# A change to a kernel

A Trainium2 kernel in raw Bass. Each change is traced through the code before it is run; then its result is given, and at the end why.

## The inputs

From the reference program:

~~~python
kernel_name = 'mk_adaln_d1_jaxref_r4_e1a56e'
~~~

The reference program's inputs, by name, type and shape:

~~~text
L0_attn_x: float32 [4, 2048, 256]
L0_attn_w_qkv: float32 [256, 768]
L0_attn_w_proj: float32 [256, 256]
L0_attn_b_proj: float32 [256]
L0_ffn_gate_w: float32 [8, 256]
L0_ffn_w_gate: float32 [8, 256, 352]
L0_ffn_w_up: float32 [8, 256, 352]
L0_ffn_w_down: float32 [8, 352, 256]
L0_ffn_sw_gate: float32 [256, 704]
L0_ffn_sw_up: float32 [256, 704]
L0_ffn_sw_down: float32 [704, 256]
L0_c: float32 [4, 256]
L0_wmod: float32 [256, 1536]
~~~

## The kernel

This version passes the check below. Parts that the changes do not touch are left out, as marked.

~~~python
from contextlib import ExitStack
import numpy as np
import concourse.bass as bass
from concourse import mybir
F32 = mybir.dt.float32
BF16 = mybir.dt.bfloat16
U32 = mybir.dt.uint32
ALU = mybir.AluOpType
ACT = mybir.ActivationFunctionType
AX = mybir.AxisListType
ds = bass.ds
P = 128
B, S, D = 4, 2048, 256
DC = D // P
H, HD = 16, 16
HALF = HD // 2
ST = 512
TPS = ST // P
SPB = S // ST
# ... lines 20 to 29 left out
SCALE = HD ** -0.5
# ... lines 31 to 38 left out
NST = B * SPB
# ... lines 40 to 42 left out
def rope_tables():
    inv = (np.float32(1.0) / np.float32(10000.0) ** (np.arange(0, HD, 2, dtype=np.float32) / np.float32(HD))).astype(np.float32)
    t = np.arange(S, dtype=np.float32)[:, None] * inv[None, :]
    cos, sin = np.cos(t).astype(np.float32), np.sin(t).astype(np.float32)
    def tiled(a):
        return np.ascontiguousarray(a.reshape(NT, P, HD).transpose(1, 0, 2))
    return tiled(np.concatenate([cos, cos], 1)), tiled(np.concatenate([-sin, sin], 1))
def block_kernel(nc, x, w_qkv, w_proj, b_proj, gate_w, w_gate, w_up, w_down, sw_gate, sw_up, sw_down,
# ... lines 51 to 63 left out
    qk_dram = nc.dram_tensor("qk_parts", (GROUPS, 2, 3, HG * HD, S), BF16, kind="Internal").ap()
    v_dram = nc.dram_tensor("v_ones", (GROUPS * S, HG * VW), F32, kind="Internal").ap()
    o_dram = nc.dram_tensor("attn_out", (GROUPS * S, HG * HD), F32, kind="Internal").ap()
    x1_dram = nc.dram_tensor("x_mid", (B * S, D), F32, kind="Internal").ap()
    h2_dram = nc.dram_tensor("h2_t", (B * SPB * P, DC * ST), F32, kind="Internal").ap()
    rows_dram = nc.dram_tensor("expert_rows", (E * REGION, D), F32, kind="Internal").ap()
    made_dram = nc.dram_tensor("expert_made", (NB * ST, D), F32, kind="Internal").ap()
    with ExitStack() as whole:
        def keep(name, shape, dt):
            return whole.enter_context(nc.sbuf_tensor(name, shape, dt))
        C = dict(
            ident=keep("ident", [P, P], F32), ident_b=keep("ident_b", [P, P], BF16),
# ... lines 76 to 79 left out
            which=keep("which_all", [P, NST * TOPK, TPS], F32),
            rank=keep("rank_all", [P, NST * TOPK, TPS], F32),
            weight=keep("weight_all", [P, NST * TPS, TOPK], F32),
            count=keep("count", [P, E], F32),
            made_at=keep("made_at", [P, NST * TOPK, TPS], U32),
# ... lines 85 to 93 left out
def setup_stage(nc, C, ident_dram, cond, wmod, gate_w):
    with ExitStack() as ctx:
        def sb(name, shape, dt=F32):
            return ctx.enter_context(nc.sbuf_tensor(name, shape, dt))
        def sem(name):
            return ctx.enter_context(nc.semaphore(name))
# ... lines 100 to 120 left out
        products = sem("su_products")
        ident, ident_b, mod_t = C["ident"], C["ident_b"], C["mod_t"]
# ... lines 123 to 125 left out
        def _(sp):
            sp.dma_start(c_row[:, :], cond).then_inc(loaded, 16)
            sp.dma_start(ident[:, :], ident_dram).then_inc(loaded, 16)
# ... lines 129 to 131 left out
        def _(act):
# ... lines 133 to 135 left out
        def _(v):
            v.wait_ge(exp_done, 1)
            v.tensor_scalar(c_den[:, :], c_exp[:, :], 1.0, None, ALU.add).then_inc(dve, 1)
# ... lines 139 to 142 left out
            v.tensor_copy(ident_b[:, :], ident[:, :])
# ... lines 144 to 149 left out
            v.wait_ge(products, 1)
# ... lines 151 to 153 left out
            v.tensor_scalar(m, m, 1.0, None, ALU.add)
            v.wait_ge(products, 2)
# ... lines 156 to 162 left out
            for b in range(B):
                v.scalar_tensor_tensor(C["ga"][:, b, :], sign[:, b, 0, :], -1.0, mag[:, b, 0, :], ALU.add, ALU.mult)
                for half in range(2):
                    v.scalar_tensor_tensor(C["gb"][:, 2 * b + half, :], sign[:, b, 1, :], -1.0, mag[:, b, 1, :],
                                           ALU.add, ALU.mult)
            v.wait_ge(products, 3)
            v.tensor_copy(C["sb"][:, :, :], ps_g[:, :, 0, :])
            v.tensor_scalar(C["cb"][:, :, :], ps_g[:, :, 1, :], 1.0, None, ALU.add)
        @block.tensor
        def _(pe):
            pe.wait_ge(loaded, 16 * loads)
            pe.wait_ge(dve, 3)
            for c in range(DC):
                pe.transpose(ps_gw[:, c, :], gw_row[:, c * P:(c + 1) * P], ident[0:E, 0:E])
            for c in range(DC):
                last = pe.transpose(ps_t[:, c, :], c_silu[:, c * P:(c + 1) * P], ident[0:B, 0:B])
# ... lines 179 to 184 left out
            last.then_inc(products, 1)
            for pair in ((GA, GB), (SB_, CB)):
# ... lines 187 to 190 left out
                        for c in range(DC):
                            last = pe.matmul(ps_g[:, b, i, :], c_rep[:, c * B + b, :], wmod_sb[:, c, g * D:(g + 1) * D],
                                             start=(c == 0), stop=(c == DC - 1))
                last.then_inc(products, 1)
# ... lines 195 to 201 stand in the diff
        def ps(name, shape, dt=F32):
            return ctx.enter_context(nc.psum_tensor(name, shape, dt))
        def sem(name):
            return ctx.enter_context(nc.semaphore(name))
        ident, mod_t = C["ident"], C["mod_t"]
        cos = sb("cos", [P, NT, HD])
        sin = sb("sin", [P, NT, HD])
        wqkv = sb("wqkv", [P, DC, 3 * D])
        x_in = sb("x_in", [P, 2, TPS, D])
        stats = sb("stats", [P, TPS, 6])
        mv = sb("mv", [P, TPS, 2])
        var = sb("var", [P, TPS])
        rstd = sb("rstd", [P, TPS])
# ... lines 215 to 224 stand in the diff
        ps_qk = ps("ps_qk", [P, 2, QK])
        ps_v = ps("ps_v", [P, 2, QK])
        ps_x = ps("ps_x", [P, 2, QC, P])
        held = sem("p1_held")
# ... lines 229 to 240 left out
        v_done = sem("p1_v")
        rope_done = sem("p1_rope")
        sum_done = sem("p1_sum")
        turned = sem("p1_turned")
# ... lines 245 to 247 left out
        part3 = sem("p1_part3")
        qk_stored = [sem(f"p1_qk_stored{i}") for i in range(2)]
        v_stored = [sem(f"p1_v_stored{i}") for i in range(2)]
        QK_DMAS, V_DMAS = 2 * QC, GPB
# ... lines 252 to 258 stand in the diff
            def body(b, last_batch):
# ... lines 260 to 266 stand in the diff
                        row = b * (GPB * S) + (hg * S + s * ST)
# ... lines 268 to 274 stand in the diff
                            g = b * GPB + (hc * 2 + half)
                            dst = qk_dram[ds(g, 1), side, :, :, s * ST:(s + 1) * ST]
                            sp.dma_start(dst.rearrange("o n r t -> r (o n) t"),
                                         parts[half * 64:half * 64 + 64, slot, :, c, :]) \
                                .then_inc(qk_stored[slot], 16)
# ... lines 280 to 286 stand in the diff
            with sp.Fori(0, B - 1) as b:
                body(b, False)
            body(B - 1, True)
            for slot in range(2):
                sp.wait_ge(qk_stored[slot], 16 * QK_DMAS * (NST // 2 + 1))
                sp.wait_ge(v_stored[slot], 16 * V_DMAS * (NST // 2 + 1))
        @block.gpsimd
        def _(pool):
            pool.memset(v_out[:, :, :, :, :].rearrange("p a t h w -> p (a t h w)"), 0.0).then_inc(pool_own, 1)
            pool.wait_ge(pool_own, 1)
# ... lines 297 to 304 stand in the diff
                pool.tensor_scalar(var[:, :], mv[:, :, 1], EPS, None, ALU.add).then_inc(pool_own, 1)
                pool.wait_ge(pool_own, u + 3)
# ... lines 307 to 340 stand in the diff
                for t in range(TPS):
                    last = v.bn_stats(stats[:, t, :], x_in[:, slot, t, :])
                last.then_inc(dve_own, 1)
                v.wait_ge(dve_own, u + 1)
                stand_alone(v, held)
                for t in range(TPS):
                    last = v.bn_aggr(mv[:, t, :], stats[:, t, :])
                last.then_inc(stat_done, 1)
            def normalise(u, slot):
                v.wait_ge(rstd_done, u + 1)
                for t in range(TPS):
                    ins = v.tensor_scalar(xn[:, slot, t, :], x_in[:, slot, t, :], mv[:, t, 0:1], rstd[:, t:t + 1],
                                          ALU.subtract, ALU.mult)
                    ins.then_inc(xn_done, 1)
                v.wait_ge(xn_done, (u + 1) * TPS)
                v.sem_inc(x_read, 1)
            def rope(u, t, tile):
                n = u * TPS + t
# ... lines 359 to 366 stand in the diff
                                sin[:, tile, 0:HALF].unsqueeze(1).to_broadcast([P, G, HALF]), ALU.mult)
                v.tensor_tensor(s[:, :, HALF:HD], src[:, :, 0:HALF],
                                sin[:, tile, HALF:HD].unsqueeze(1).to_broadcast([P, G, HALF]), ALU.mult) \
                    .then_inc(rope_done, 1)
            def leave(u, t, slot):
# ... lines 372 to 402 stand in the diff
            act.sem_inc(v_done, 2)
            def modulate(u, slot, b):
                for c in range(DC):
                    act.wait_ge(ht_turned, u * DC + (c + 1))
                    stand_alone(act, held)
                    act.activation(h_t[:, slot, c, :], ps_ht[:, c, :], ACT.Identity,
                                   bias=mod_t[:, M_SA + c, ds(b, 1)], scale=mod_t[:, M_CA + c, ds(b, 1)]) \
                        .then_inc(ht_done, 1)
            def take_v(u, t, slot, turn):
                if t == 0:
                    act.wait_ge(v_stored[slot], turn * (16 * V_DMAS))
                act.wait_ge(qk_done, u * TPS + (t + 1))
                act.activation(v_out[:, slot, t, :, 0:HD],
                               ps_v[:, t % 2, 0:D].rearrange("p (h d) -> p h d", d=HD), ACT.Copy).then_inc(v_done, 1)
# ... lines 417 to 455 stand in the diff
                    for t in range(TPS):
                        if c == 0:
                            pe.wait_ge(xn_done, u * TPS + (t + 1))
                        last = pe.transpose(ps_ht[:, c, t * P:(t + 1) * P], xn[:, slot, t, c * P:(c + 1) * P], ident[:, :])
                    last.then_inc(ht_turned, 1)
            def products(u, t, slot):
                n = u * TPS + t
                if t == 0:
                    pe.wait_ge(ht_done, u * DC + (DC + 2))
                pe.wait_ge(rope_done, n + 1)
                pe.wait_ge(v_done, n + 1)
                for c in range(DC):
                    pe.matmul(ps_qk[:, t % 2, :], h_t[:, slot, c, t * P:(t + 1) * P], wqkv[:, c, 0:QK],
                              start=(c == 0), stop=(c == DC - 1))
                for c in range(DC):
                    last = pe.matmul(ps_v[:, t % 2, 0:D], h_t[:, slot, c, t * P:(t + 1) * P], wqkv[:, c, QK:3 * D],
                                     start=(c == 0), stop=(c == DC - 1))
# ... lines 473 to 501 stand in the diff
    POSITIONS = [(qt, kc) for qt in reversed(range(NQ)) for kc in range(TPS * (qt + 1))]
    NPOS = len(POSITIONS)
    STEPS = 2 * NPOS
    LAST_OF = [u for u, (qt, kc) in enumerate(POSITIONS) if kc == TPS * (qt + 1) - 1]
    LATE = TPS * (NQ - 1)
    PIECES = [(kt, qi, h) for kt in reversed(range(NQ)) for qi in reversed(range(TPS * kt, NT)) for h in range(HG)]
    LATE_END = 1 + max(i for i, (kt, qi, h) in enumerate(PIECES) if qi >= LATE)
    LATE_LAG = 8
    ITEMS = ["turn rest"] + PIECES[:LATE_END + LATE_LAG] + ["turn late"] + PIECES[LATE_END + LATE_LAG:]
    NITEM = len(ITEMS)
    COUNT = ((HG * TPS, LATE, TPS), (HG * LATE, 0, LATE))
# ... lines 513 to 537 stand in the diff
        def ps(name, shape, dt=F32):
            return ctx.enter_context(nc.psum_tensor(name, shape, dt))
        def sem(name):
            return ctx.enter_context(nc.semaphore(name))
        ident, ident_b = C["ident"], C["ident_b"]
# ... lines 543 to 555 left out
        o_out = sb("o_out", [P, 2, TPS * HG, HD])
# ... lines 557 to 563 left out
        qk_in = [[sem(f"p2_in{s}_{r}") for r in range(NQ)] for s in range(2)]
# ... lines 565 to 573 left out
        max_in = [[sem(f"p2_max{s}_{l}") for l in range(2)] for s in range(2)]
# ... lines 575 to 581 left out
        def _(sp):
            def load_region(g, slot, r):
                cols = slice(r * ST, (r + 1) * ST)
                for stack, side, which in ((k_st, 1, KPART), (q_st, 0, QPART)):
                    for i, part in enumerate(which):
                        sp.dma_start(stack[i * HD:(i + 1) * HD, slot, :, cols],
                                     qk_dram[ds(g, 1), side, part, :, cols].rearrange("o (h d) t -> d (o h) t", d=HD)) \
# ... lines 589 to 607 left out
            def body(it, par, loads, maxima):
                g = it * 2 + par
                store_max(g, par, 1)
                for k in range(NQ):
                    if k == 2 and maxima:
                        store_max(g + 1, 1 - par, 0)
                    if loads:
                        sp.wait_ge(scored, g * STEPS + 2 * (LAST_OF[k] + 1))
                        load_region(g + 2, par, NQ - 1 - k)
                    store_o(g, k)
                if loads:
                    sp.wait_ge(pv_done, g * NPOS + (NPOS + PSLOTS))
                    load_v(g + 2, par)
# ... lines 621 to 627 left out
            with sp.Fori(0, GROUPS // 2 - 1) as it:
# ... lines 629 to 635 left out
        def _(pool):
# ... lines 637 to 647 left out
        def _(act):
            act.sem_inc(exp_done, 2)
            act.sem_inc(o_copied, 1)
            def copy_o(g, k):
                act.wait_ge(pv_done, g * NPOS + (LAST_OF[k] + 1 + PSLOTS))
                act.wait_ge(o_turned, g * NQ + (k + 1))
                act.activation(o_t[:, k % 2, :], ps_o[:, :], ACT.Copy).then_inc(o_copied, 1)
            with act.Fori(0, GROUPS) as g:
                for u, (qt, kc) in enumerate(POSITIONS):
                    j = max(0, kc - TPS * qt)
                    for pair in range(2):
                        act.wait_ge(scored, g * STEPS + (2 * u + pair + 1))
                        if pair == 0:
                            act.wait_ge(pv_done, g * NPOS + (u + 1))
# ... lines 662 to 667 left out
        def _(v):
# ... lines 669 to 671 left out
            def piece(gm, what, count):
                kt, qi, h = what
                w = min(ST, (qi + 1) * P - kt * ST)
                dst = piece_late[:, h * TPS + qi - LATE, kt:kt + 1] if qi >= LATE else \
                    piece_rest[:, h * LATE + qi, kt:kt + 1]
# ... lines 677 to 691 left out
            def item(gm, i, base, stored):
                count_slot[0] = (i + 1) % 2
                what = ITEMS[i]
                if what == "turn rest":
# ... lines 696 to 698 left out
                elif what == "turn late":
# ... lines 700 to 706 left out
            def divide(g, k):
                v.wait_ge(o_turned, g * NQ + (k + 1 + 2))
                flat = ps_t[:, :, :].rearrange("p t (h w) -> p (t h) w", w=VW)
                v.reciprocal(o_inv[:, k % 2, :], flat[:, :, HD]).then_inc(inv_own, 1)
                v.wait_ge(inv_own, g * NQ + (k + 1))
                v.wait_ge(o_stored[k % 2], g * (16 * NQ // 2) + 16 * (k // 2 + 1))
                v.tensor_tensor(o_out[:, k % 2, :, :], flat[:, :, 0:HD],
                                o_inv[:, k % 2, :].unsqueeze(2).to_broadcast([P, TPS * HG, HD]), ALU.mult) \
                    .then_inc(o_done, 1)
            def body(it, par, maxima):
                g = it * 2 + par
                base = g * NITEM + (NITEM - 1)
                stored = ((max_in[par][0], (it + 1) * (16 * MAX_DMAS)),
                          (max_in[1 - par][1], (it + 1) * (16 * MAX_DMAS)))
                for u in range(NPOS):
# ... lines 722 to 726 left out
                if maxima:
                    negate(g + 1, 1, base + NITEM)
                divide(g, NQ - 1)
            for i in range(1, NITEM):
                item(0, i, -1, (None, None))
            negate(0, 1, NITEM - 1)
            with v.Fori(0, GROUPS // 2 - 1) as it:
# ... lines 734 to 738 left out
        def _(pe):
# ... lines 740 to 742 left out
            def item(gm, i, base, slot, turn):
                bank = (i + 1) % 2
                what = ITEMS[i]
                pe.wait_ge(m_taken, base + i + 1)
                if isinstance(what, str):
                    l = 1 if what == "turn rest" else 0
                    pe.wait_ge(max_own, (gm - l) * 2 + (l + 1))
                    stand_alone(pe, held)
                    pe.transpose(ps_m[0:COUNT[l][0], bank, 0:P], nmax[l][:, :], ident[:, :]).then_inc(m_done, 1)
                    return
                kt, qi, h = what
                if i == 1 or ITEMS[i - 1][0] != kt:
                    pe.wait_ge(qk_in[slot][kt], turn * (16 * LOADS))
                w = min(ST, (qi + 1) * P - kt * ST)
                diag = kt == qi // TPS
                last = pe.matmul(ps_m[:, bank, 0:w], q_st[0:ROWS, slot, h, qi * P:(qi + 1) * P],
                                 k_st[0:ROWS, slot, h, kt * ST:kt * ST + w], start=True, stop=not diag)
# ... lines 760 to 762 left out
            def scores(g, u, slot, pair):
                qt, kc = POSITIONS[u]
                diag = kc >= TPS * qt
                j = max(0, kc - TPS * qt)
                pe.wait_ge(exp_done, g * STEPS + (2 * u + pair + 1))
                for hh in range(2):
                    h = 2 * pair + hh
                    last = pe.matmul(ps_s[:, pair, hh, j * P:ST],
                                     k_st[0:ROWS + MROWS, slot, h, kc * P:(kc + 1) * P],
                                     q_st[0:ROWS + MROWS, slot, h, qt * ST + j * P:(qt + 1) * ST],
# ... lines 773 to 777 left out
            def values(g, u, slot, pair):
                qt, kc = POSITIONS[u]
                j = max(0, kc - TPS * qt)
                if kc == 0:
                    pe.wait_ge(o_copied, g * NQ + (NQ - 1 - qt + 1))
                pe.wait_ge(exp_done, g * STEPS + (2 * u + pair + 1 + 2))
                for h in (2 * pair, 2 * pair + 1):
                    last = pe.matmul(ps_o[h * VW:(h + 1) * VW, j * P:ST], vs[:, slot, kc, h * VW:(h + 1) * VW],
                                     probs[:, u % PSLOTS, h, j * P:ST], start=(kc == 0),
                                     stop=(kc == TPS * (qt + 1) - 1), skip_group_check=True)
                if pair == 1:
                    last.then_inc(pv_done, 1)
            def turn_o(g, k):
                pe.wait_ge(o_copied, g * NQ + (k + 1 + 1))
                pe.wait_ge(o_done, g * NQ + (k + 1))
                for t in range(TPS):
                    last = pe.transpose(ps_t[:, t, :], o_t[:, k % 2, t * P:(t + 1) * P], ident[:, :])
                last.then_inc(o_turned, 1)
            def body(it, par, maxima):
                g = it * 2 + par
                base = g * NITEM + (NITEM - 1)
                credits = 1 if par else 0
                for u, (qt, kc) in enumerate(POSITIONS):
                    if u == 0:
# ... lines 802 to 817 stand in the diff
                        turn_o(g, LAST_OF.index(u - 2))
                turn_o(g, NQ - 1)
            for i in range(1, NITEM):
                item(0, i, -1, 0, 1)
            pe.wait_ge(max_in[0][0], 16 * MAX_DMAS)
            for pair in range(2):
                scores(0, 0, 0, pair)
            with pe.Fori(0, GROUPS // 2 - 1) as it:
# ... lines 826 to 829 left out
def middle_stage(nc, C, o_dram, x_flat, w_proj, b_proj, iota_dram, x1_dram, h2_dram,
                 rows_dram):
    FIRST, LAST = -4, NST
    RSLOTS = 4
    def steps_of(run, engine):
        def within(u):
            return lambda k: 0 <= u + k < NST
        for u in range(FIRST, SPB):
            run(u // SPB, u % SPB, within(u))
        with engine.Fori(1, B - 1) as b:
            for s in range(SPB):
                run(b, s, lambda k: True)
        for u in range((B - 1) * SPB, LAST + 1):
            run(u // SPB, u % SPB, within(u))
    with ExitStack() as ctx:
        def sb(name, shape, dt=F32):
            return ctx.enter_context(nc.sbuf_tensor(name, shape, dt))
        def ps(name, shape, dt=F32):
            return ctx.enter_context(nc.psum_tensor(name, shape, dt))
        def sem(name):
            return ctx.enter_context(nc.semaphore(name))
        ident, ga, gate_t, sb_row, cb_row = (C[k] for k in ("ident", "ga", "gate_t", "sb", "cb"))
# ... lines 852 to 913 left out
        turned = sem("p3_turned")
# ... lines 915 to 936 left out
        def _(sp):
# ... lines 938 to 940 left out
            def load(u, slot, b, part):
                sp.wait_ge(o_read, u + 1)
                sp.wait_ge(xb_done, u + 1)
                for hg in range(GPB):
                    sp.dma_start(o_in[:, slot, :, hg * HG * HD:(hg + 1) * HG * HD],
                                 o_dram[ds(b * (GPB * S) + (hg * S + part * ST), ST), :]
                                 .rearrange("(t p) d -> p t d", p=P)).then_inc(in_done[slot], 16)
                sp.dma_start(x_in[:, slot, :, :], x_flat[ds(u * ST, ST), :].rearrange("(t p) d -> p t d", p=P)) \
                    .then_inc(in_done[slot], 16)
            def run(b, s, has):
                u = b * SPB + s
                if has(4):
                    load(u + 4, s % 2, b + 1, s)
                if has(2):
                    sp.wait_ge(x1_done, u + 3)
                    sp.dma_start(x1_dram[ds((u + 2) * ST, ST), :].rearrange("(t p) d -> p t d", p=P), x1[:, s % 2, :, :]) \
                        .then_inc(x1_stored[s % 2], 16)
                if has(1):
                    sp.wait_ge(h2_done, u * DC + (2 * DC + 2))
                    sp.dma_start(h2_dram[ds((u + 1) * P, P), :], h2[:, (s + 1) % 2, :, :].rearrange("p c t -> p (c t)")) \
                        .then_inc(h2_stored[(s + 1) % 2], 16)
# ... lines 962 to 964 left out
            steps_of(run, sp)
            for slot in range(2):
                sp.wait_ge(x1_stored[slot], 16 * (NST // 2 + 1))
                sp.wait_ge(h2_stored[slot], 16 * (NST // 2 + 1))
        @block.gpsimd
        def _(pool):
# ... lines 971 to 993 left out
            def run(b, s, has):
                u = b * SPB + s
                slot = s % 2
                turn = b * 2 + (s // 2 + 2)
                if has(2):
                    pool.wait_ge(in_done[slot], turn * (16 * IN_DMAS))
# ... lines 1000 to 1003 left out
                if has(1):
                    pool.wait_ge(stat_done, u + 2)
                    stand_alone(pool, held)
                    pool.tensor_scalar(var[:, :], mv[:, :, 1], EPS, None, ALU.add).then_inc(pool_own, 1)
                    pool.wait_ge(pool_own, u + 4)
                    pool.tensor_tensor(rstd[:, :], var[:, :], power[:, :], ALU.pow).then_inc(rstd_done, 1)
                if has(2):
                    pool.wait_ge(xb_done, u + 3 + 2)
                    pool.wait_ge(y_done, u + 3 + 1)
                    pool.wait_ge(x1_stored[slot], turn * 16)
# ... lines 1014 to 1020 left out
        def _(act):
            act.sem_inc(ot_done, 2)
            act.sem_inc(h2_done, 2)
            def run(b, s, has):
                u = b * SPB + s
                if has(3):
                    act.wait_ge(ot_read, u + 4)
                    act.wait_ge(o_read, u + 4 + 2)
                    for c in range(DC):
                        act.activation(o_t[:, (s + 1) % 2, c, :], ps_o[:, c, :], ACT.Copy).then_inc(ot_done, 1)
# ... lines 1031 to 1033 left out
                if has(1):
                    act.wait_ge(h2_stored[(s + 1) % 2], b * 32 + (16 * ((s + 1) // 2) + 16))
                    for c in range(DC):
                        act.wait_ge(turned, u * DC + (c + 1 + DC))
                        act.activation(h2[:, (s + 1) % 2, c, :], ps_h[:, c, :], ACT.Copy).then_inc(h2_done, 1)
            steps_of(run, act)
        @block.vector
        def _(v):
# ... lines 1042 to 1061 left out
            def normalise(u, slot, rslot, b):
# ... lines 1063 to 1072 left out
                v.tensor_tensor(rows[:, rslot, :, :], scaled[:, :, :], sb_row[:, ds(b, 1), :].to_broadcast([P, TPS, D]),
                                ALU.add).then_inc(rows_done, 1)
# ... lines 1075 to 1101 left out
            def choose(u):
# ... lines 1103 to 1128 left out
                v.tensor_tensor(chosen[:, :, :], hit[:, 0, :, :], hit[:, 1, :, :], ALU.add).then_inc(chosen_done, 1)
                assert n[0] == ROUTE
            def run(b, s, has):
# ... lines 1132 to 1147 left out
        def _(pe):
            pe.sem_inc(o_read, 2)
            pe.sem_inc(ot_read, 1)
            def front(u, slot, turn):
                pe.wait_ge(in_done[slot], turn * (16 * IN_DMAS))
# ... lines 1153 to 1164 left out
            def back(u, slot, rslot):
                pe.wait_ge(rows_done, u + 1)
                pe.wait_ge(h2_done, u * DC + DC)
                for c in range(DC):
                    for t in range(TPS):
                        last = pe.transpose(ps_h[:, c, t * P:(t + 1) * P], rows[:, rslot, t, c * P:(c + 1) * P], ident[:, :])
                    last.then_inc(turned, 1)
# ... lines 1172 to 1186 left out
            def run(b, s, has):
                u = b * SPB + s
                if has(-1):
                    ranks(u - 1)
                if has(3):
                    front(u + 3, (s + 1) % 2, b * 2 + ((s + 3) // 2 + 1))
                if has(1):
                    back(u + 1, (s + 1) % 2, (s + 1) % RSLOTS)
# ... lines 1195 to 1197 left out
def expert_stage(nc, C, rows_dram, made_dram, steps_dram, plan_dram, w_gate, w_up, w_down):
# ... lines 1199 to 1202 left out
    with ExitStack() as ctx:
        def sb(name, shape, dt=F32):
            return ctx.enter_context(nc.sbuf_tensor(name, shape, dt))
        def ps(name, shape, dt=F32):
            return ctx.enter_context(nc.psum_tensor(name, shape, dt))
        def sem(name):
            return ctx.enter_context(nc.semaphore(name))
        ident, count = C["ident"], C["count"]
# ... lines 1211 to 1238 left out
        ps_x = ps("ps_x4", [P, DC, ST])
# ... lines 1240 to 1256 left out
        def _(sp):
# ... lines 1258 to 1268 left out
            def load(j, slot, reused):
# ... lines 1270 to 1285 left out
            def body(it, slots, last):
                for slot in slots:
                    j = it * 2 + slot
                    if not last:
                        load(j + 1, 1 - slot, True)
                    sp.wait_ge(made_done, j + 2)
                    sp.dma_start(made_dram[ds(j * ST, ST), :].rearrange("(t p) d -> p t d", p=P), made[:, slot, :, :]) \
                        .then_inc(made_stored[slot], 16)
# ... lines 1294 to 1301 left out
        def _(pool):
            pool.memset(zeros[:, :, :].rearrange("p t d -> p (t d)"), 0.0).then_inc(zeroed, 1)
        @block.scalar
        def _(act):
            act.sem_inc(silu_done, 2)
            act.sem_inc(xt_done, DC)
            def copy_x(j, slot):
                for c in range(DC):
                    act.wait_ge(x_turned, j * DC + (c + 1 + DC))
                    act.activation(x_t[:, slot, c, :], ps_x[:, c, :], ACT.Copy).then_inc(xt_done, 1)
            def body(it, slots, last):
                for slot in slots:
                    j = it * 2 + slot
                    for i, (f, m) in enumerate(CHUNKS):
                        half = (slot + i) % 2
                        act.wait_ge(gu_done, j * NC + (i + 1))
                        act.wait_ge(hid_done, j * NC + (i + 1))
                        act.activation(act_g[0:m, half, :], ps_g[0:m, half, :], ACT.Silu).then_inc(silu_done, 1)
                        if i == 1 and not last:
                            copy_x(j + 1, 1 - slot)
# ... lines 1322 to 1326 left out
        def _(v):
# ... lines 1328 to 1367 left out
            def body(it, slots):
                for slot in slots:
                    j = it * 2 + slot
                    for i, (f, m) in enumerate(CHUNKS):
                        half = (slot + i) % 2
                        v.wait_ge(silu_done, j * NC + (i + 1 + 2))
                        v.wait_ge(down_done, j * NC + (i + 1))
                        v.tensor_tensor(hid[0:m, i, :], act_g[0:m, half, :], ps_u[0:m, half, :], ALU.mult) \
                            .then_inc(hid_done, 1)
                    v.wait_ge(down_done, j * NC + 2 * NC)
                    v.wait_ge(made_stored[slot], it * 16 + 16)
                    v.tensor_copy(made[:, slot, :, :], ps_d[:, :, :]).then_inc(made_done, 1)
# ... lines 1380 to 1383 left out
        def _(pe):
            pe.sem_inc(x_turned, DC)
            pe.sem_inc(down_done, NC)
            def turn(j, slot, turn_no):
# ... lines 1388 to 1415 left out
            def body(it, slots, last):
                for slot in slots:
                    j = it * 2 + slot
                    for i in range(NC):
                        up(j, i, slot, it + 1)
                        if i > 0:
                            down(j, i - 1, slot)
                        if i == 1 and not last:
                            turn(j + 1, 1 - slot, it + (1 + slot))
                    down(j, NC - 1, slot)
# ... lines 1426 to 1429 left out
def shared_stage(nc, C, h2_dram, x1_dram, made_dram, sw_gate, sw_up, sw_down, out_flat):
# ... lines 1431 to 1435 left out
    with ExitStack() as ctx:
        def sb(name, shape, dt=F32):
            return ctx.enter_context(nc.sbuf_tensor(name, shape, dt))
        def ps(name, shape, dt=F32):
            return ctx.enter_context(nc.psum_tensor(name, shape, dt))
        def sem(name):
            return ctx.enter_context(nc.semaphore(name))
# ... lines 1443 to 1452 left out
        first = sb("first", [P, TPS, D])
# ... lines 1454 to 1483 left out
        def _(sp):
# ... lines 1485 to 1488 left out
            def load(u, slot):
                sp.wait_ge(h2_read, u + 1)
                sp.wait_ge(out_done, u + 1)
                sp.dma_start(h2[:, slot, :, :].rearrange("p c t -> p (c t)"), h2_dram[ds(u * P, P), :]) \
                    .then_inc(in_done[slot], 16)
                sp.dma_start(x1[:, slot, :, :], x1_dram[ds(u * ST, ST), :].rearrange("(t p) d -> p t d", p=P)) \
                    .then_inc(in_done[slot], 16)
            def body(it, last):
                for slot in range(2):
                    u = it * 2 + slot
                    if not (last and slot):
                        load(u + 1, 1 - slot)
                    sp.wait_ge(out_done, u + 1 + 2)
                    sp.dma_start(out_flat[ds(u * ST, ST), :].rearrange("(t p) d -> p t d", p=P), y_out[:, :, :]) \
                        .then_inc(stored, 16)
# ... lines 1504 to 1508 left out
            sp.wait_ge(stored, 16 * (NST + 1))
        @block.gpsimd
        def _(pool):
# ... lines 1512 to 1523 left out
            def body(it, last):
                for slot in range(2):
                    u = it * 2 + slot
                    if not (last and slot):
                        gather(u + 1, 1 - slot)
                    pool.wait_ge(in_done[slot], it * 32 + 32)
                    pool.wait_ge(gated_done, u + 1 + 1)
                    pool.wait_ge(stored, u * 16 + 16)
                    pool.tensor_tensor(y_out[:, :, :], gated[:, :, :], x1[:, slot, :, :], ALU.add).then_inc(out_done, 1)
# ... lines 1533 to 1537 left out
        def _(act):
# ... lines 1539 to 1547 left out
        def _(v):
# ... lines 1549 to 1564 left out
            with v.Fori(0, NST // 2) as it:
# ... lines 1566 to 1570 left out
                for slot in range(2):
# ... lines 1572 to 1582 left out
                    v.tensor_tensor(total[:, :, :], ps_d[:, slot, :, :], mix[:, :, :], ALU.add).then_inc(summed, 1)
# ... lines 1584 to 1588 left out
        def _(pe):
# ... lines 1590 to 1639 left out
~~~

## The check

Each version is built for the chip and then run in the instruction-level simulator with its race detector on. The run must end, and the outputs must be finite and agree with the reference within bounds. A version can fail by a data race, a semaphore race, a deadlock, NaN or inf, wrong values, a read of memory that it has not written, or a refusal by the build. The simulator fills memory that was never written with NaN and refuses most reads of bytes that still belong to an earlier tile.

## Change 1, to the kernel above

~~~diff
--- before.py
+++ after.py
@@ -195,7 +195,22 @@
 def qkv_stage(nc, C, x_flat, w_qkv, cos_dram, sin_dram, qk_dram, v_dram):
     QK = 2 * D
     QC = QK // P
-    NST = B * SPB
+    def steps_of(run, engine):
+        def around(b, s, has):
+            def tile(t, k):
+                back = 1 if t < k else 0
+                v = s - back
+                return (b * SPB + v, (t - k) % TPS, v % 2, b * 2 + (v // 2 + 1)) if has(-back) else None
+            return tile
+        def within(u):
+            return lambda k: 0 <= u + k < NST
+        for u in range(-1, SPB):
+            run(u // SPB, u % SPB, within(u)(1), around(u // SPB, u % SPB, within(u)))
+        with engine.Fori(1, B - 1) as b:
+            for s in range(SPB):
+                run(b, s, True, around(b, s, lambda k: True))
+        for u in range((B - 1) * SPB, NST + 1):
+            run(u // SPB, u % SPB, within(u)(1), around(u // SPB, u % SPB, within(u)))
     with ExitStack() as ctx:
         def sb(name, shape, dt=F32):
             return ctx.enter_context(nc.sbuf_tensor(name, shape, dt))
@@ -215,10 +230,10 @@
         power = sb("power", [P, TPS])
         xn = sb("xn", [P, 2, TPS, D])
         h_t = sb("h_t", [P, 2, DC, ST])
-        rot_c = sb("rot_c", [P, 2, QK])
-        rot_s = sb("rot_s", [P, 2, QK])
-        qk = sb("qk", [P, 2, QK])
-        rest = sb("rest", [P, 2, QC, P])
+        rot_c = sb("rot_c", [P, TPS, QK])
+        rot_s = sb("rot_s", [P, TPS, QK])
+        qk = sb("qk", [P, TPS, QK])
+        rest = sb("rest", [P, TPS, QC, P])
         parts = sb("parts", [P, 2, 3, QC, ST], BF16)
         v_out = sb("v_out", [P, 2, TPS, H, VW])
         ps_ht = ps("ps_ht", [P, DC, ST])
@@ -252,7 +267,7 @@
         block = ctx.enter_context(nc.Block())
         @block.sync
         def _(sp):
-            def load(u, slot, turn):
+            def load(u, slot):
                 sp.wait_ge(x_read, u + 1)
                 sp.dma_start(x_in[:, slot, :, :], x_flat[ds(u * ST, ST), :].rearrange("(t p) d -> p t d", p=P)) \
                     .then_inc(x_loaded[slot], 16)
@@ -260,7 +275,7 @@
                 for s in range(SPB):
                     u = b * SPB + s
                     if not (last_batch and s == SPB - 1):
-                        load(u + 1, (s + 1) % 2, None)
+                        load(u + 1, (s + 1) % 2)
                     slot = s % 2
                     sp.wait_ge(v_done, (u + 1) * TPS + 2)
                     for hg in range(GPB):
@@ -268,7 +283,7 @@
                         sp.dma_start(v_dram[ds(row, ST), :].rearrange("(t p) d -> p t d", p=P),
                                      v_out[:, slot, :, hg * HG:(hg + 1) * HG, :].rearrange("p t h w -> p t (h w)")) \
                             .then_inc(v_stored[slot], 16)
-                    sp.wait_ge(part3, (u + 1) * TPS + 2)
+                    sp.wait_ge(part3, (u + 1) * TPS + TPS)
                     for c in range(QC):
                         side, hc = c // DC, c % DC
                         for half in range(2):
@@ -280,7 +295,7 @@
             for slot in range(2):
                 sp.sem_inc(qk_stored[slot], 16 * QK_DMAS)
                 sp.sem_inc(v_stored[slot], 16 * V_DMAS)
-            load(0, 0, 0)
+            load(0, 0)
             sp.dma_start(wqkv[:, :, :], w_qkv.rearrange("(c p) n -> p c n", p=P)).then_inc(consts, 16)
             sp.dma_start(cos[:, :, :], cos_dram).then_inc(consts, 16)
             sp.dma_start(sin[:, :, :], sin_dram).then_inc(consts, 16)
@@ -297,8 +312,8 @@
             pool.memset(v_out[:, :, :, :, HD:HD + 1].rearrange("p a t h w -> p (a t h) w"), 1.0).then_inc(const_init, 1)
             pool.memset(power[:, :], -0.5).then_inc(pool_own, 1)
             pool.wait_ge(pool_own, 2)
-            pool.sem_inc(sum_done, 2)
-            pool.sem_inc(part3, 2)
+            pool.sem_inc(sum_done, TPS)
+            pool.sem_inc(part3, TPS)
             def rstds(u):
                 pool.wait_ge(stat_done, u + 1)
                 stand_alone(pool, held)
@@ -307,34 +322,27 @@
                 pool.tensor_tensor(rstd[:, :], var[:, :], power[:, :], ALU.pow).then_inc(rstd_done, 1)
             def add(u, t):
                 n = u * TPS + t
-                pool.wait_ge(rope_done, n + 1 + 2)
+                pool.wait_ge(rope_done, n + 1 + TPS)
                 pool.wait_ge(turned, n + 1)
-                pool.tensor_tensor(qk[:, t % 2, :], rot_c[:, t % 2, :], rot_s[:, t % 2, :], ALU.add).then_inc(sum_done, 1)
+                pool.tensor_tensor(qk[:, t, :], rot_c[:, t, :], rot_s[:, t, :], ALU.add).then_inc(sum_done, 1)
             def third(u, t, slot):
                 pool.wait_ge(part2, u * TPS + (t + 1))
-                pool.tensor_tensor(parts[:, slot, 2, :, t * P:(t + 1) * P], rest[:, t % 2, :, :],
+                pool.tensor_tensor(parts[:, slot, 2, :, t * P:(t + 1) * P], rest[:, t, :, :],
                                    parts[:, slot, 1, :, t * P:(t + 1) * P], ALU.subtract).then_inc(part3, 1)
-            def body(b, last_batch):
-                for s in range(SPB):
-                    u = b * SPB + s
-                    add(u, 0)
-                    if not (last_batch and s == SPB - 1):
-                        rstds(u + 1)
-                    add(u, 1)
-                    third(u, 0, s % 2)
-                    add(u, 2)
-                    third(u, 1, s % 2)
-                    add(u, 3)
-                    third(u, 2, s % 2)
-                    third(u, 3, s % 2)
-            rstds(0)
-            with pool.Fori(0, B - 1) as b:
-                body(b, False)
-            body(B - 1, True)
+            def run(b, s, more, tile):
+                for t in range(TPS):
+                    if tile(t, 0):
+                        add(b * SPB + s, t)
+                    if t == 0 and more:
+                        rstds(b * SPB + s + 1)
+                    if tile(t, 3):
+                        u, tt, slot, _ = tile(t, 3)
+                        third(u, tt, slot)
+            steps_of(run, pool)
         @block.vector
         def _(v):
             v.sem_inc(x_read, 2)
-            v.sem_inc(rope_done, 2)
+            v.sem_inc(rope_done, TPS)
             v.sem_inc(rest_done, 2)
             def stat(u, slot, turn):
                 v.wait_ge(x_loaded[slot], turn * 16)
@@ -359,8 +367,8 @@
                 v.wait_ge(qk_done, n + 1)
                 v.wait_ge(sum_done, n + 1)
                 src = ps_qk[:, t % 2, :].rearrange("p (g d) -> p g d", d=HD)
-                c = rot_c[:, t % 2, :].rearrange("p (g d) -> p g d", d=HD)
-                s = rot_s[:, t % 2, :].rearrange("p (g d) -> p g d", d=HD)
+                c = rot_c[:, t, :].rearrange("p (g d) -> p g d", d=HD)
+                s = rot_s[:, t, :].rearrange("p (g d) -> p g d", d=HD)
                 G = QK // HD
                 v.tensor_tensor(c, src, cos[:, tile, :].unsqueeze(1).to_broadcast([P, G, HD]), ALU.mult)
                 v.tensor_tensor(s[:, :, 0:HALF], src[:, :, HALF:HD],
@@ -372,31 +380,21 @@
                 n = u * TPS + t
                 v.wait_ge(part1, n + 1)
                 v.wait_ge(part3, n + 1)
-                v.tensor_tensor(rest[:, t % 2, :, :], ps_x[:, t % 2, :, :],
+                v.tensor_tensor(rest[:, t, :, :], ps_x[:, t % 2, :, :],
                                 parts[:, slot, 0, :, t * P:(t + 1) * P], ALU.subtract).then_inc(rest_done, 1)
-            def body(b, last_batch):
-                for s in range(SPB):
-                    u = b * SPB + s
-                    more = not (last_batch and s == SPB - 1)
-                    turn = b * 2 + ((s + 1) // 2 + 1)
-                    rope(u, 0, s * TPS)
-                    if more:
-                        stat(u + 1, (s + 1) % 2, turn)
-                    rope(u, 1, s * TPS + 1)
-                    leave(u, 0, s % 2)
-                    if more:
-                        normalise(u + 1, (s + 1) % 2)
-                    rope(u, 2, s * TPS + 2)
-                    leave(u, 1, s % 2)
-                    rope(u, 3, s * TPS + 3)
-                    leave(u, 2, s % 2)
-                    leave(u, 3, s % 2)
-            stat(0, 0, 1)
-            normalise(0, 0)
+            def run(b, s, more, tile):
+                for t in range(TPS):
+                    if tile(t, 0):
+                        rope(b * SPB + s, t, s * TPS + t)
+                    if t == 0 and more:
+                        stat(b * SPB + s + 1, (s + 1) % 2, b * 2 + ((s + 1) // 2 + 1))
+                    if tile(t, 3):
+                        u, tt, slot, _ = tile(t, 3)
+                        leave(u, tt, slot)
+                    if t == 1 and more:
+                        normalise(b * SPB + s + 1, (s + 1) % 2)
             v.wait_ge(consts, 16 * 3)
-            with v.Fori(0, B - 1) as b:
-                body(b, False)
-            body(B - 1, True)
+            steps_of(run, v)
         @block.scalar
         def _(act):
             act.sem_inc(ht_done, 2)
@@ -417,39 +415,29 @@
             def first(u, t, slot, turn):
                 if t == 0:
                     act.wait_ge(qk_stored[slot], turn * (16 * QK_DMAS))
-                act.wait_ge(turned, u * TPS + (t + 1 + 2))
+                act.wait_ge(turned, u * TPS + (t + 1 + TPS))
                 act.activation(parts[:, slot, 0, :, t * P:(t + 1) * P], ps_x[:, t % 2, :, :], ACT.Copy) \
                     .then_inc(part1, 1)
             def second(u, t, slot):
                 act.wait_ge(rest_done, u * TPS + (t + 1 + 2))
-                act.activation(parts[:, slot, 1, :, t * P:(t + 1) * P], rest[:, t % 2, :, :], ACT.Copy) \
+                act.activation(parts[:, slot, 1, :, t * P:(t + 1) * P], rest[:, t, :, :], ACT.Copy) \
                     .then_inc(part2, 1)
-            def body(b, last_batch):
-                for s in range(SPB):
-                    u, slot = b * SPB + s, s % 2
-                    turn = b * 2 + (s // 2 + 1)
-                    take_v(u, 0, slot, turn)
-                    take_v(u, 1, slot, turn)
-                    first(u, 0, slot, turn)
-                    second(u, 0, slot)
-                    take_v(u, 2, slot, turn)
-                    first(u, 1, slot, turn)
-                    second(u, 1, slot)
-                    take_v(u, 3, slot, turn)
-                    if not (last_batch and s == SPB - 1):
-                        modulate(u + 1, (s + 1) % 2, b + 1 if s == SPB - 1 else b)
-                    first(u, 2, slot, turn)
-                    second(u, 2, slot)
-                    first(u, 3, slot, turn)
-                    second(u, 3, slot)
-            modulate(0, 0, 0)
+            def run(b, s, more, tile):
+                for t in range(TPS):
+                    if t == 2 and more:
+                        modulate(b * SPB + s + 1, (s + 1) % 2, b + (s + 1) // SPB)
+                    if tile(t, 0):
+                        take_v(b * SPB + s, t, s % 2, b * 2 + (s // 2 + 1))
+                    if tile(t, 2):
+                        first(*tile(t, 2))
+                    if tile(t, 3):
+                        u, tt, slot, _ = tile(t, 3)
+                        second(u, tt, slot)
             act.wait_ge(const_init, 1)
-            with act.Fori(0, B - 1) as b:
-                body(b, False)
-            body(B - 1, True)
+            steps_of(run, act)
         @block.tensor
         def _(pe):
-            pe.sem_inc(turned, 2)
+            pe.sem_inc(turned, TPS)
             def turn_h(u, slot):
                 for c in range(DC):
                     pe.wait_ge(ht_done, u * DC + (c + 1))
@@ -473,29 +461,22 @@
                 last.then_inc(qk_done, 1)
             def turn_qk(u, t):
                 n = u * TPS + t
-                pe.wait_ge(sum_done, n + 1 + 2)
+                pe.wait_ge(sum_done, n + 1 + TPS)
                 pe.wait_ge(rest_done, n + 1)
                 for c in range(QC):
-                    last = pe.transpose(ps_x[:, t % 2, c, :], qk[:, t % 2, c * P:(c + 1) * P], ident[:, :])
+                    last = pe.transpose(ps_x[:, t % 2, c, :], qk[:, t, c * P:(c + 1) * P], ident[:, :])
                 last.then_inc(turned, 1)
-            def body(b, last_batch):
-                for s in range(SPB):
-                    u = b * SPB + s
-                    products(u, 0, s % 2)
-                    products(u, 1, s % 2)
-                    turn_qk(u, 0)
-                    products(u, 2, s % 2)
-                    turn_qk(u, 1)
-                    products(u, 3, s % 2)
-                    if not (last_batch and s == SPB - 1):
-                        turn_h(u + 1, (s + 1) % 2)
-                    turn_qk(u, 2)
-                    turn_qk(u, 3)
-            turn_h(0, 0)
+            def run(b, s, more, tile):
+                for t in range(TPS):
+                    if tile(t, 0):
+                        products(b * SPB + s, t, s % 2)
+                    if tile(t, 2):
+                        u, tt, _, _ = tile(t, 2)
+                        turn_qk(u, tt)
+                    if t == 2 and more:
+                        turn_h(b * SPB + s + 1, (s + 1) % 2)
             pe.wait_ge(consts, 16 * 3)
-            with pe.Fori(0, B - 1) as b:
-                body(b, False)
-            body(B - 1, True)
+            steps_of(run, pe)
 def attention_stage(nc, C, qk_dram, v_dram, o_dram):
     MROWS = 2
     NQ = SPB
@@ -513,25 +494,9 @@
     PSLOTS = 4
     LOADS = 2 * len(QPART)
     MAX_DMAS = MROWS * HG
-    FIXED = P // 2
-    def position_cost(u):
-        qt, kc = POSITIONS[u]
-        return ST - max(0, kc - TPS * qt) * P + FIXED if u else 0
-    def item_cost(i):
-        if isinstance(ITEMS[i], str):
-            return P
-        kt, qi, h = ITEMS[i]
-        return min(ST, (qi + 1) * P - kt * ST) + FIXED
     def items_at(u):
-        def upto(u):
-            done = sum(position_cost(k) for k in range(u + 1)) / sum(position_cost(k) for k in range(NPOS))
-            whole, costs = sum(item_cost(i) for i in range(NITEM)), 0
-            for i in range(NITEM):
-                if costs + item_cost(i) > done * whole + 1e-6:
-                    return i
-                costs += item_cost(i)
-            return NITEM
-        return range(upto(u - 1) if u else 0, upto(u))
+        a, b = (NITEM * (u - 1) // (NPOS - 1), NITEM * u // (NPOS - 1)) if u else (0, 0)
+        return range(a, b)
     with ExitStack() as ctx:
         def sb(name, shape, dt=F32):
             return ctx.enter_context(nc.sbuf_tensor(name, shape, dt))
@@ -802,16 +767,16 @@
                         pe.wait_ge(v_in[par], (it + 1) * (16 * NQ))
                     todo = [i for i in items_at(u) if maxima or i == 0]
                     for step in range(4):
-                        if step % 2 == 1:
-                            values(g, u, par, step // 2)
+                        if step >= 2:
+                            values(g, u, par, step - 2)
                         elif u + 1 < NPOS:
                             if step == 0 and u == LAST_OF[0]:
                                 pe.wait_ge(max_in[par][1], (it + 1 + credits) * (16 * MAX_DMAS))
-                            scores(g, u + 1, par, step // 2)
+                            scores(g, u + 1, par, step)
                         elif maxima:
                             if step == 0:
                                 pe.wait_ge(max_in[1 - par][0], (it + 1 + par) * (16 * MAX_DMAS))
-                            scores(g + 1, 0, 1 - par, step // 2)
+                            scores(g + 1, 0, 1 - par, step)
                         for i in todo[len(todo) * step // 4:len(todo) * (step + 1) // 4]:
                             item(g + 1, i, base, 1 - par, it + (1 + par))
                     if u - 2 in LAST_OF:
~~~

### Trace

1. Hunks in order.
   - `steps_of`/`around` replace the `body` loops of gpsimd, vector, scalar and tensor in the qkv stage, and the local `NST` is dropped, leaving the global 16.
   - `rot_c`, `rot_s`, `qk` and `rest` go from 2 to 4 slots.
   - sync: `load` loses an unused argument, and the `part3` wait becomes `+ TPS`.
   - gpsimd: credits on `sum_done` and `part3` go 2 to 4; `add` waits `rope_done` at `n + 1 + TPS`; new `run`.
   - vector: the `rope_done` credit goes 2 to 4, `rest_done` stays 2; rope and leave index by t; new `run`.
   - scalar: `first` waits `turned` with `+ TPS`; new `run`.
   - tensor: the `turned` credit becomes 4; `turn_qk` waits `sum_done` at `+ TPS`; new `run`.
   - attention: `items_at` is split evenly; the step order becomes scores, scores, values, values.

2. Edges of `steps_of`. At u=-1, b=-1 and s=3. `within(-1)(0)` is false, so no tile runs, and `more` is true: `stat(0, 0, -2+3=1)`, `normalise(0,0)`, `modulate(0,0,-1+1=0)` and `turn_h(0,0)` all have correct arguments. At u=16, b=4 and s=0, only tiles with t<k exist: v=-1, u=15, slot 1, turn 8+0=8. The old body gave 3*2+(3//2+1)=8, which agrees. At u=15 `more` is 16<16, false. Tiles are non-empty tuples, hence true even at u=0. The index arithmetic closes.

3. Space. Four buffers each grow by 2*512*4 = 4096 bytes per partition, 16 KiB in all. The other visible qkv buffers come to tens of KiB against roughly 208 KiB usable. Nothing is near the limit on the printed shapes.

4. Four-slot buffers. `rope` n waits `sum_done >= n+1`; credit 4 means add n-4 is done, so rot slot t is free. `add` n waits `turned >= n+1`, so turn_qk n-4 has read `qk[:, t]`. It also waits `rope_done >= n+5`, so rope n is done. `leave` n waits `part3 >= n+1`, so third n-4 has finished with `rest[:, t]`. The store waits `part3 >= (u+1)*4+4`, all four thirds of u. These credits match their slot counts.

5. `ps_x` keeps two slots. `turn_qk` n waits `rest_done >= n+1` with credit 2, so leave n-2 is done, and leave n-2 itself waited `part1`, so first n-2 has read too. `second` waits `rest_done >= n+3`, leave n. `ps_x` closes.

6. `ps_qk` and `ps_v` also keep two slots. `take_v` increments `v_done` with its credit still 2, so `pe.wait_ge(v_done, n + 1)` orders product n after take_v n-2. Another wait in `products` is `pe.wait_ge(rope_done, n + 1)`, which the diff leaves alone, while the credit is now `v.sem_inc(rope_done, TPS)`. Before, 2 plus n-1 ropes was required, meaning rope n-2. Now 4 plus n-3 ropes suffices, meaning only rope n-4. The reader in question is rope n-2, through `src = ps_qk[:, t % 2, :]`. Does another edge order it before product n?

7. Middle trip, n=10. PE's step order is products(k), turn_qk(k-2). Before products(10) it has waited in turn_qk(7) for `rest_done >= 8`, which is credit 2 plus leaves 0 to 5. The vector queue issues rope(8), then leave(5), in its step 8, and rope's reads precede it on that queue, which the Trainium skill's VectorE page describes as held back until the previous operation drains. The page warns this is not a visibility fence for a read after a write, but here the earlier operation only reads `ps_qk`. Rope(8) is therefore indirectly before products(10). In general turn_qk(n-3) waits for leave(n-5), in vector step n-2, after rope(n-2). Steady state is covered, provided leave(n-5) exists: n >= 5.

8. First trips, n=2. PE has run products(0) and products(1); no turn_qk has been issued, because `tile(t, 2)` for t<2 at u=0 asks `within(0)(-1)`, false. products(2) waits `rope_done >= 3`: the credit of 4 meets this at once. It waits `v_done >= 3`: credit 2 plus take_v(0). `take_v` waits only `v_stored` and `qk_done`, not rope. The `ht_done` wait is for t == 0 only. No edge from rope(0) exists. products(2) writes `ps_qk[:, 0, :]` with `start=True`; rope(0) reads the same bytes in three tensor_tensor instructions, released by `qk_done >= 1`.

9. n=3 needs rope(1). Its `rope_done >= 4` is met by credit alone; turn_qk(0) before it waits `sum_done >= 5`, hence add(0) and rope(0) only, and `rest_done >= 1` by credit. Could turn_h(1) at PE step 2 supply the edge? It waits `xn_done` from `normalise(1)`, which vector issues in step 1 after rope(1). That closes n=3, since turn_h precedes products(3). For n=4, `rope_done >= 5` needs rope(0), turn_qk(1) needs add(1) and `rest_done >= 2` by credit, and modulate(1) again traces only to normalise(1). Rope(2) is unordered there too.

10. Could products(2) be late enough in time to be harmless? ScalarE's copy of 256 columns is one instruction, while rope(0) issues three with PSUM sources. Either way no semaphore fixes the order, and the detector judges order. Both accesses also share one bank: `QK` is 512 fp32, 2048 bytes. The Trainium skill's PSUM page says a TensorE write and VectorE read of one bank and quadrant at once is an error.

11. Deadlock in qkv. Vector leave(n-3) at step n needs first(n-3), at ACT step n-1, and turn_qk(n-3), at PE step n-1. PE turn_qk(n-2) needs leave(n-4), at vector step n-1, and add(n-2), at pool step n-2. Pool third(n-3) needs second(n-3), at ACT step n, after leave(n-3). `modulate` at t=2 needs turn_h after products(t=2), whose v_done comes from take_v(t=0). All dependencies point backwards.

12. Attention. scores(u+1, pair) waits `exp_done >= 2u+pair+3` with credit 2, so exp (u,pair) has read its `ps_s` slot; values keep their waits. NPOS is 16+12+8+4=40, so `items_at(39)` ends at NITEM, and u=1 starts at item 0, ahead of the `max_in` wait at u=15. "turn late" stands about three quarters through, before u=39. The vector loop is in left-out lines and shares `items_at` only as far as can be seen. No fault is visible.

13. Weighing. The steady state is held together by the leave/turn_qk chain, but products(2) against rope(0), and products(4) against rope(2), have no ordering at all, because the `rope_done` credit grew while `ps_qk` kept two slots. That missing order is present on every schedule and comes in the first stage after setup. The forecast is a data race on `ps_qk`, TensorE's write against VectorE's read.

Verdict before the run: it fails with a data race (chance of passing: 6 in 100).

### Result

The version failed with a data race.

~~~text
PsumBankConflict: PSUM bank conflict (core 0): PE WRITE(ps_qk) and the earlier DVE READ(ps_qk) both use PSUM bank 2, partitions 0-31, and nothing orders them: the earlier instruction is DVE instruction #41 and engine PE is only synchronized with DVE instructions through #38.
Prior Instruction I-1039 : DVE TensorTensor out=[dt.float32@rot_s_set+8:[[2048, 128], [16, 32], [1, 8]]] in=[dt.float32@ps_qk_set:[[1024, 128], [16, 32], [1, 8]], dt.float32@sin_set+8:[[256, 128], [0, 32], [1, 8]]] op=AluOpType.mult  update:S[p1_rope]++1
Current Instruction I-2307 :  PE Matmult wait:S[p1_v]>=3 out=[dt.float32@ps_qk_set:[[1024, 128], [1, 512]]] in=[dt.float32@wqkv_set:[[1536, 128], [1, 512]], dt.float32@h_t_set+256:[[2048, 128], [1, 128]]] start_tensor_calc=True stop_tensor_calc=False tile_size=(128, 128) tile_position=(0, 0) 
~~~

## Trying a fix

Step 6, with step 8's `n=2`, found this: the PE write (I-2307) is `products(2)`, the DVE read #41 `rope(0)`'s last. Credit `TPS` leaves `rope_done >= n + 1` two short; `ps_qk` still has two slots, so the wait must count two more.

~~~diff
--- before.py
+++ after.py
@@ -451,5 +451,5 @@
                 if t == 0:
                     pe.wait_ge(ht_done, u * DC + (DC + 2))
-                pe.wait_ge(rope_done, n + 1)
+                pe.wait_ge(rope_done, n + 1 + 2)
                 pe.wait_ge(v_done, n + 1)
                 for c in range(DC):
~~~

With a credit of 4, `n + 3` requires rope n-2, the last reader of the `ps_qk` slot; n = 0 and 1 pass on credit. `rope(n-2)` needs only `products(n-2)`, `add(n-6)` and earlier vector work, so no cycle appears. The four-slot buffers keep their matching counts, and `v_done` and `rest_done` keep credit 2. The remaining risk is a second fault in the reordered attention items, whose vector side is partly left out. Chance of passing: 88 in 100.

The patched version deadlocked.

~~~text
DeadlockException: Deadlock detected!
simulate(): machine quiescent with 21 timeline(s) still parked — deadlock:
  core 0 I-1082: parked on SemWait { wait: SyncWait { sync_type: semaphore, id: 108, ant_name: Some("p1_x_loaded0"), wait_mode: sem_ge_imm, wait_value: Some(32), wait_reg: None }, receive_overhead_ns: 7 }
  core 0 I-1083: parked on DeviceAcquire { device: Engine { engine: DVE, component: WAIT_STAGE }, role: OTHER, parts: DeviceParts { mask: 65535, mode: 0 } }
  core 0 I-1084: parked on DeviceAcquire { device: Engine { engine: DVE, component: WAIT_STAGE }, role: OTHER, parts: DeviceParts { mask: 65535, mode: 0 } }
  core 0 I-1085: parked on DeviceAcquire { device: Engine { engine: DVE, component: WAIT_STAGE }, role: OTHER, parts: DeviceParts { mask: 65535, mode: 0 } }
[cut]
~~~

### A second try, on top of the first

The first fault is gone; a deadlock it hid now shows. DVE waits for `p1_x_loaded0` at 32: `stat(2, 0, 2)`, issued in `run(0, 1)` at t = 0. Sync issues `load(2)` only at the top of its u = 1 body, behind u = 0's wait `part3 >= 8`: credit 4 plus all four thirds. The fourth, `third(0, 3)`, needs `leave(0, 3)`, which the new vector `run` issues two tiles after `stat(2)`. The old `body` finished every leave of u - 1 before `stat(u + 1)`. Step 11 left sync out. A repair must take the load off that store's tail: issue `load(u + 2)` at the top of body u, with `load(1, 1)` in the prologue. Moving `stat` later instead would disturb the new order.

~~~diff
--- before.py
+++ after.py
@@ -275,6 +275,6 @@
                 for s in range(SPB):
                     u = b * SPB + s
-                    if not (last_batch and s == SPB - 1):
-                        load(u + 1, (s + 1) % 2)
+                    if not (last_batch and s >= SPB - 2):
+                        load(u + 2, s % 2)
                     slot = s % 2
                     sp.wait_ge(v_done, (u + 1) * TPS + 2)
@@ -297,4 +297,5 @@
                 sp.sem_inc(v_stored[slot], 16 * V_DMAS)
             load(0, 0)
+            load(1, 1)
             sp.dma_start(wqkv[:, :, :], w_qkv.rearrange("(c p) n -> p c n", p=P)).then_inc(consts, 16)
             sp.dma_start(cos[:, :, :], cos_dram).then_inc(consts, 16)
~~~

`load(u + 2)` waits `x_read >= u + 3`, credit 2 plus `normalise(u)`, the last reader of that slot, issued before `rope(u, 0)`. `stat(u + 1)` then needs only the thirds of u - 2, whose last leave is two tiles earlier on the vector queue. Loads 0 to 15 each occur once, so the `x_loaded` counts stand. The risk left is the attention stage, which no run has reached with its new order. Chance of passing: 85 in 100.

The patched version passed the check.

The run confirms both repairs together: the race and the deadlock are gone, and the change's interleaving stays; it was not run on a chip. `n + 1 + 2` asks for rope n-2, exactly what two slots need. No overlap appears given up, since `take_v` of u already depends on `normalise(u)`. "needs only the thirds of u - 2" leaves out two waits that `load(u + 1)` also follows: the `v_done` wait of body u - 2 and its own `x_read >= u + 2`. The last `take_v` of u - 2 and `normalise(u - 1)`, which they wait for, stand on their queues ahead of work that the last of those thirds needs, so they close no cycle.

## Why change 1 failed

The deciding rules are in the code. A buffer of two slots allows a lead of two, whatever credit its semaphore starts with. Before the change a credit of 2 made the unchanged wait require rope n-2.

The second rule: a load must not stand in an in-order queue behind a store that needs work which the consumer issues after waiting for that load. Formerly the vector `body` left every tile of u before it began the next u, so sync could safely store u before issuing `load(u + 2)`. The new vector `run` carries the last three leaves past that point.

A run on a chip could go wrong by the first fault in two ways. If the accesses overlap in time, the PSUM page says that a TensorE write during a VectorE read of one bank and quadrant raises `PSUM_COLLISION` and mostly returns wrong data. Even without an overlap, the matmul can overwrite rope's source before it is read.

The trace in hindsight. The forecast of a data race was right; steps 6 and 8 decided it.

Step 11 is wrong: it calls every dependency backwards but never follows the sync queue. Step 4 had noted that the store waits for all four thirds of u; step 11 did not set that against the next load, and the run with the race mended deadlocked there.

Step 7 overstates that VectorE work is "held back until the previous operation drains"; the page adds that a next op that is not held starts earlier, and held depends on start quadrants. Its conclusion for n >= 5 can rest on the strict FIFO queue instead.

Step 9's second pair, products(4) against rope(2), recounts correctly but no run shows it; the patched version requires 4 + 3 = 7 there, so it does not have it. Step 12 leaned on left-out vector lines; the patched version keeps that attention code, which supports its finding for the simulator.

To carry over. When a change raises a semaphore's starting credit because one buffer got more slots, recompute every wait on that semaphore, especially one guarding another buffer that kept its old slot count, and test it at the first trips, before later chains supply an indirect order. When a change moves work across a loop boundary, follow every in-order queue, the one that issues the DMAs included: a load behind a store may now wait for work that stands after the load's own consumer.
